# Relation pass of a four-layer GNN kernel: chunk groups reordered, and the per-window transform output moved from PSUM bank 2 to bank 7 with new waits

A Trainium2 kernel in raw Bass, reviewed for correctness before it was run.

## The reference

~~~python
import numpy as np
import jax
import jax.numpy as jnp
def _softmax(x, axis=-1):
    return jax.nn.softmax(x, axis=axis)
def _gelu(x):
    return jax.nn.gelu(x, approximate=True)
def _silu(x):
    return jax.nn.silu(x)
def _sigmoid(x):
    return jax.nn.sigmoid(x)
def _layernorm(x, axis=-1, eps=1e-05):
    m = jnp.mean(x, axis=axis, keepdims=True)
    v = jnp.var(x, axis=axis, keepdims=True)
    return (x - m) / jnp.sqrt(v + eps)
def _scatter_add(tgt, idx, src, axis=0):
    return tgt.at[idx].add(src)
def _segment_sum(src, seg, n):
    return jax.ops.segment_sum(src, seg, n)
kernel_name = 'mk_gnn_preln_d4_gnn_r8_bb3ce4'
def setup_inputs(seed: int=0):
    np.random.seed(seed)
    _w = jnp.asarray
    def _rec_inputs():
        import jax
        import jax.numpy as jnp
        _gk = jax.random.key(seed)
        x = -0.000202 + 1 * jax.random.normal(jax.random.fold_in(_gk, 1), (6250, 64), jnp.float32)
        _s = jax.random.randint(jax.random.fold_in(_gk, 2), (100000,), 0, 6250, jnp.int32)
        _d = jax.random.randint(jax.random.fold_in(_gk, 3), (100000,), 0, 6250, jnp.int32)
        _loop = jnp.arange(6250, dtype=jnp.int32)
        src = jnp.concatenate([_s, _d, _loop])
        dst = jnp.concatenate([_d, _s, _loop])
        _o = jnp.argsort(dst, stable=True)
        src = src[_o]
        dst = dst[_o]
        edge_type_8 = jax.random.randint(jax.random.fold_in(_gk, 13), (206250,), 0, 8, jnp.int32)
        edge_weight = jax.random.uniform(jax.random.fold_in(_gk, 14), (206250,), jnp.float32, 0.0, 1)
        return (x, src, dst, edge_type_8, edge_weight)
    x, src, dst, edge_type_8, edge_weight = _rec_inputs()
    def _L0_gnn_setup():
        import jax, jax.numpy as jnp
        import numpy as np
        N = 12500
        E = 200000
        DIM = 64
        HEADS = 4
        CH = DIM // HEADS
        NEG_SLOPE = 0.2
        LN_EPS = 1e-05
        key = jax.random.key(seed)
        ks = jax.random.split(key, 6)
        x = jax.random.normal(ks[0], (N, DIM), dtype=jnp.float32)
        edge_index = jax.random.randint(ks[1], (2, E), 0, N, dtype=jnp.int64)
        scale = 1.0 / np.sqrt(DIM)
        W = jax.random.normal(ks[2], (DIM, HEADS * CH), dtype=jnp.float32) * scale
        att_src = jax.random.normal(ks[3], (HEADS, CH), dtype=jnp.float32) * scale
        att_dst = jax.random.normal(ks[4], (HEADS, CH), dtype=jnp.float32) * scale
        bias = jnp.zeros((HEADS * CH,), dtype=jnp.float32)
        gamma = jnp.ones((DIM,), dtype=jnp.float32)
        beta = jnp.zeros((DIM,), dtype=jnp.float32)
        return dict(x=x, edge_index=edge_index, W=W, att_src=att_src, att_dst=att_dst, bias=bias, gamma=gamma, beta=beta)
    _L0_gnn_all = _L0_gnn_setup()
    _L0_gnn_in = {k: v for k, v in _L0_gnn_all.items() if k in ('W', 'att_src', 'att_dst', 'bias', 'gamma', 'beta')}
    del _L0_gnn_all
    def _L1_gnn_setup():
        import jax, jax.numpy as jnp
        import numpy as np
        N_NODES = 12500
        N_EDGES = 200000
        D_FEAT = 64
        D_OUT = 64
        key = jax.random.key(seed)
        k1, k2, k3, k4 = jax.random.split(key, 4)
        vertices = jax.random.normal(k1, (N_NODES, D_FEAT), dtype=jnp.float32)
        edges = jax.random.randint(k2, (2, N_EDGES), 0, N_NODES, dtype=jnp.int64)
        weight = jax.random.normal(k3, (D_OUT, D_FEAT), dtype=jnp.float32) * (1.0 / np.sqrt(D_FEAT))
        bias = jax.random.normal(k4, (D_OUT,), dtype=jnp.float32) * 0.01
        return {'vertices': vertices, 'edges': edges, 'weight': weight, 'bias': bias}
    _L1_gnn_all = _L1_gnn_setup()
    _L1_gnn_in = {k: v for k, v in _L1_gnn_all.items() if k in ('weight', 'bias')}
    del _L1_gnn_all
    def _L2_gnn_setup():
        import jax, jax.numpy as jnp
        import numpy as np
        N_NODES = 9375
        N_EDGES = 150000
        IN_DIM = 64
        OUT_DIM = 64
        key = jax.random.key(seed)
        k1, k2, k3, k4, k5, k6 = jax.random.split(key, 6)
        x = jax.random.normal(k1, (N_NODES, IN_DIM), dtype=jnp.float32)
        edge_weight = jax.random.uniform(k2, (N_EDGES,), dtype=jnp.float32)
        W = jax.random.normal(k3, (OUT_DIM, IN_DIM), dtype=jnp.float32) * (1.0 / np.sqrt(IN_DIM))
        b = jax.random.normal(k4, (OUT_DIM,), dtype=jnp.float32) * 0.01
        edge_src = jax.random.randint(k5, (N_EDGES,), 0, N_NODES, dtype=jnp.int32)
        edge_dst = jax.random.randint(k6, (N_EDGES,), 0, N_NODES, dtype=jnp.int32)
        return {'x': x, 'edge_weight': edge_weight, 'W': W, 'b': b, 'edge_src': edge_src, 'edge_dst': edge_dst}
    _L2_gnn_all = _L2_gnn_setup()
    _L2_gnn_in = {k: v for k, v in _L2_gnn_all.items() if k in ('W', 'b')}
    del _L2_gnn_all
    def _L3_gnn_setup():
        import jax, jax.numpy as jnp
        import numpy as np
        N_NODES = 6250
        N_EDGES = 100000
        D_IN, D_HID, D_OUT = (64, 64, 64)
        N_REL, N_BASES = (8, 4)
        def _per_edge_inv_deg(dst, edge_type, n_nodes, n_rel):
            deg = jnp.zeros((n_rel, n_nodes), jnp.float32).at[edge_type, dst].add(1.0)
            return 1.0 / jnp.maximum(deg[edge_type, dst], 1.0)
        def _rgcn_conv(x, src, dst, edge_type, inv_deg, basis, comp, root, bias):
            n_nodes = x.shape[0]
            xs = x[src]
            c = comp[edge_type]
            m = c[:, 0:1] * (xs @ basis[0])
            for b in range(1, basis.shape[0]):
                m = m + c[:, b:b + 1] * (xs @ basis[b])
            agg = jax.ops.segment_sum(m * inv_deg[:, None], dst, num_segments=n_nodes)
            return agg + x @ root + bias
        key = jax.random.key(seed)
        ks = jax.random.split(key, 12)
        x = jax.random.normal(ks[0], (N_NODES, D_IN), dtype=jnp.float32)
        src = jax.random.randint(ks[1], (N_EDGES,), 0, N_NODES)
        dst = jax.random.randint(ks[2], (N_EDGES,), 0, N_NODES)
        edge_index = jnp.stack([src, dst]).astype(jnp.int64)
        edge_type = jax.random.randint(ks[3], (N_EDGES,), 0, N_REL).astype(jnp.int64)
        s = 0.1
        return {'x': x, 'edge_index': edge_index, 'edge_type': edge_type, 'basis1': jax.random.normal(ks[4], (N_BASES, D_IN, D_HID), jnp.float32) * s, 'comp1': jax.random.normal(ks[5], (N_REL, N_BASES), jnp.float32) * s, 'root1': jax.random.normal(ks[6], (D_IN, D_HID), jnp.float32) * s, 'bias1': jnp.zeros((D_HID,), jnp.float32), 'basis2': jax.random.normal(ks[7], (N_BASES, D_HID, D_OUT), jnp.float32) * s, 'comp2': jax.random.normal(ks[8], (N_REL, N_BASES), jnp.float32) * s, 'root2': jax.random.normal(ks[9], (D_HID, D_OUT), jnp.float32) * s, 'bias2': jnp.zeros((D_OUT,), jnp.float32)}
    _L3_gnn_all = _L3_gnn_setup()
    _L3_gnn_in = {k: v for k, v in _L3_gnn_all.items() if k in ('basis1', 'comp1', 'root1', 'bias1', 'basis2', 'comp2', 'root2', 'bias2')}
    del _L3_gnn_all
    return {'x': x, 'src': src, 'dst': dst, 'edge_type_8': edge_type_8, 'edge_weight': edge_weight, 'L0_gnn_W': _L0_gnn_in['W'], 'L0_gnn_att_src': _L0_gnn_in['att_src'], 'L0_gnn_att_dst': _L0_gnn_in['att_dst'], 'L0_gnn_bias': _L0_gnn_in['bias'], 'L0_gnn_gamma': _L0_gnn_in['gamma'], 'L0_gnn_beta': _L0_gnn_in['beta'], 'L1_gnn_weight': _L1_gnn_in['weight'], 'L1_gnn_bias': _L1_gnn_in['bias'], 'L2_gnn_W': _L2_gnn_in['W'], 'L2_gnn_b': _L2_gnn_in['b'], 'L3_gnn_basis1': _L3_gnn_in['basis1'], 'L3_gnn_comp1': _L3_gnn_in['comp1'], 'L3_gnn_root1': _L3_gnn_in['root1'], 'L3_gnn_bias1': _L3_gnn_in['bias1'], 'L3_gnn_basis2': _L3_gnn_in['basis2'], 'L3_gnn_comp2': _L3_gnn_in['comp2'], 'L3_gnn_root2': _L3_gnn_in['root2'], 'L3_gnn_bias2': _L3_gnn_in['bias2']}
def reference(x, src, dst, edge_type_8, edge_weight, L0_gnn_W, L0_gnn_att_src, L0_gnn_att_dst, L0_gnn_bias, L0_gnn_gamma, L0_gnn_beta, L1_gnn_weight, L1_gnn_bias, L2_gnn_W, L2_gnn_b, L3_gnn_basis1, L3_gnn_comp1, L3_gnn_root1, L3_gnn_bias1, L3_gnn_basis2, L3_gnn_comp2, L3_gnn_root2, L3_gnn_bias2):
    import jax
    import jax.numpy as jnp
    def _L0_gnn_ref(x, edge_index, W, att_src, att_dst, bias, gamma, beta):
        import jax, jax.numpy as jnp
        import numpy as np
        N = 12500
        E = 200000
        DIM = 64
        HEADS = 4
        CH = DIM // HEADS
        NEG_SLOPE = 0.2
        LN_EPS = 1e-05
        n = x.shape[0]
        loops = jnp.arange(n, dtype=edge_index.dtype)
        src = jnp.concatenate([edge_index[0], loops])
        dst = jnp.concatenate([edge_index[1], loops])
        h = (x @ W).reshape(n, HEADS, CH)
        a_src = jnp.einsum('nhc,hc->nh', h, att_src)
        a_dst = jnp.einsum('nhc,hc->nh', h, att_dst)
        e = a_src[src] + a_dst[dst]
        e = jax.nn.leaky_relu(e, NEG_SLOPE)
        m = jax.ops.segment_max(e, dst, num_segments=n)
        e = jnp.exp(e - m[dst])
        s = jax.ops.segment_sum(e, dst, num_segments=n)
        alpha = e / (s[dst] + 1e-16)
        msg = h[src] * alpha[:, :, None]
        out = jax.ops.segment_sum(msg, dst, num_segments=n)
        out = out.reshape(n, HEADS * CH) + bias
        y = x + out
        mu = jnp.mean(y, axis=-1, keepdims=True)
        var = jnp.var(y, axis=-1, keepdims=True)
        return (y - mu) / jnp.sqrt(var + LN_EPS) * gamma + beta
    def _L1_gnn_ref(vertices, edges, weight, bias):
        import jax, jax.numpy as jnp
        import numpy as np
        N_NODES = 12500
        N_EDGES = 200000
        D_FEAT = 64
        D_OUT = 64
        n_vertices = vertices.shape[0]
        idx = jnp.arange(n_vertices, dtype=edges.dtype)
        dst = jnp.concatenate([edges[0], idx])
        src = jnp.concatenate([edges[1], idx])
        agg = jax.ops.segment_sum(vertices[src], dst, num_segments=n_vertices)
        deg = jax.ops.segment_sum(jnp.ones_like(dst, dtype=vertices.dtype), dst, num_segments=n_vertices)
        agg = agg * (jnp.clip(deg, 1.0, None) ** (-0.5))[:, None]
        return agg @ weight.T + bias
    def _L2_gnn_ref(x, edge_weight, W, b, edge_src, edge_dst):
        import jax, jax.numpy as jnp
        import numpy as np
        N_NODES = 9375
        N_EDGES = 150000
        IN_DIM = 64
        OUT_DIM = 64
        msgs = x[edge_src] * edge_weight[:, None]
        agg = jax.ops.segment_sum(msgs, edge_dst, num_segments=x.shape[0])
        return agg @ W.T + b
    def _L3_gnn_ref(x, edge_index, edge_type, basis1, comp1, root1, bias1, basis2, comp2, root2, bias2):
        import jax, jax.numpy as jnp
        import numpy as np
        N_NODES = 6250
        N_EDGES = 100000
        D_IN, D_HID, D_OUT = (64, 64, 64)
        N_REL, N_BASES = (8, 4)
        def _per_edge_inv_deg(dst, edge_type, n_nodes, n_rel):
            deg = jnp.zeros((n_rel, n_nodes), jnp.float32).at[edge_type, dst].add(1.0)
            return 1.0 / jnp.maximum(deg[edge_type, dst], 1.0)
        def _rgcn_conv(x, src, dst, edge_type, inv_deg, basis, comp, root, bias):
            n_nodes = x.shape[0]
            xs = x[src]
            c = comp[edge_type]
            m = c[:, 0:1] * (xs @ basis[0])
            for b in range(1, basis.shape[0]):
                m = m + c[:, b:b + 1] * (xs @ basis[b])
            agg = jax.ops.segment_sum(m * inv_deg[:, None], dst, num_segments=n_nodes)
            return agg + x @ root + bias
        src, dst = (edge_index[0], edge_index[1])
        inv_deg = _per_edge_inv_deg(dst, edge_type, x.shape[0], comp1.shape[0])
        h = _rgcn_conv(x, src, dst, edge_type, inv_deg, basis1, comp1, root1, bias1)
        h = jax.nn.relu(h)
        return _rgcn_conv(h, src, dst, edge_type, inv_deg, basis2, comp2, root2, bias2)
    edge_index = jnp.stack([src, dst])
    h = jnp.maximum(_layernorm(x, axis=-1), 0.0)
    x = x + _L0_gnn_ref(h, edge_index, L0_gnn_W, L0_gnn_att_src, L0_gnn_att_dst, L0_gnn_bias, L0_gnn_gamma, L0_gnn_beta)
    h = jnp.maximum(_layernorm(x, axis=-1), 0.0)
    x = x + _L1_gnn_ref(h, edge_index, L1_gnn_weight, L1_gnn_bias)
    h = jnp.maximum(_layernorm(x, axis=-1), 0.0)
    x = x + _L2_gnn_ref(h, edge_weight, L2_gnn_W, L2_gnn_b, src, dst)
    h = jnp.maximum(_layernorm(x, axis=-1), 0.0)
    x = x + _L3_gnn_ref(h, edge_index, edge_type_8, L3_gnn_basis1, L3_gnn_comp1, L3_gnn_root1, L3_gnn_bias1, L3_gnn_basis2, L3_gnn_comp2, L3_gnn_root2, L3_gnn_bias2)
    return x
_drawn_inputs = setup_inputs
def setup_inputs(seed=0):
    import zlib
    import numpy as np
    out = dict(_drawn_inputs(seed))
    spreads = {'L0_gnn_bias': (0.0, 0.1),
     'L0_gnn_gamma': (1.0, 0.2),
     'L0_gnn_beta': (0.0, 0.1),
     'L3_gnn_bias1': (0.0, 0.8),
     'L3_gnn_bias2': (0.0, 2.0)}
    factors = {'L0_gnn_att_dst': 23.013,
     'L1_gnn_bias': 8.0,
     'L2_gnn_b': 54.049,
     'L3_gnn_basis1': 3.805,
     'L3_gnn_comp1': 5.111,
     'L3_gnn_basis2': 5.169,
     'L3_gnn_comp2': 8.0}
    for name, (base, spread) in spreads.items():
        noise = np.random.default_rng([zlib.crc32(name.encode()), seed]).standard_normal(out[name].shape)
        drawn = base * np.exp(spread * noise) if base else spread * noise
        out[name] = jnp.asarray(drawn.astype(out[name].dtype))
    for name, factor in factors.items():
        out[name] = (out[name] * factor).astype(out[name].dtype)
    return out
~~~

## The kernel before

This version failed with a data race:

~~~text
PsumBankConflict: PSUM bank conflict (core 0): DVE READ(PS) and the earlier PE WRITE(PS) both use PSUM bank 2, partitions 0-31, and nothing orders them: the earlier instruction is PE instruction #49044 and engine DVE is only synchronized with PE instructions through #49037. Two engines may not access one 2048-byte PSUM bank within the same 32-partition quadrant at the same time, reads included and whether or not their bytes overlap (here partitions 0-127 on PE and 0-127 on DVE): the bank is one single-ported RAM per partition and the hardware does not arbitrate. On trn2 the NEFF runs to completion and NRT reports TRAINIUM_NC_ERROR_TYPE_PSUM_COLLISION (NRT_EXEC_COMPLETED_WITH_ERR, code 1004), a colliding read can return corrupted data and a colliding Activation or DVE write is mostly dropped; measured for every pairing of a PE write, an Activation read or write and a DVE read or write in one block, clean across quadrants and across banks. Order the two with a semaphore wait, or put them on different banks. (neuron-cc's scheduler fences such pairs, in a pass concourse does not run; Tile serializes the accesses to each PSUM bank.)
Prior Instruction I-8851 :  PE Matmult out=[dt.float32@PS_set+1410:[[4096, 128], [1, 64]]] in=[dt.float32@Wpair_set+192:[[512, 128], [1, 64]], dt.float32@arena_set+11336:[[16384, 128], [1, 128]]] start_tensor_calc=False stop_tensor_calc=True tile_size=(128, 128) tile_position=(0, 0)  update:S[z_out]++1
[cut]
~~~

Parts that the change does not touch are left out, as marked.

~~~python
import concourse.bass as bass
from concourse import mybir
from contextlib import ExitStack
NODES = 6250
EDGES = 206250
DIM = 64
HEADS = 4
CH = DIM // HEADS
RELS = 8
BASES = 4
SLOPE = 0.2
EPS = 1e-5
P = 128
WINDOWS = -(-NODES // P)
TAIL = NODES - (WINDOWS - 1) * P
ROWS = WINDOWS * P
COLS = -(-EDGES // P)
LASTW = WINDOWS - 1
PADNODE = ROWS - 1
assert PADNODE >= NODES
CHUNK = 7
CHUNKS = WINDOWS // CHUNK
assert CHUNK * CHUNKS == WINDOWS
HALVES = (slice(0, 4 * CHUNK), slice(4 * CHUNK, WINDOWS))
PARTS = 3
WIDE = DIM + 2 * HEADS
TW = 3 * WIDE
BIG = 1e30
RANGE = 80.0
NJ = 37
KEYS = 4 * WINDOWS
CPW = WINDOWS + 1
COLV = WINDOWS + 3
GS = (10, 8, 8, 8, 8, 8)
G0 = (0, 10, 18, 26, 34, 42)
NG = len(GS)
assert sum(GS) == CPW
HALF = G0[3]
MC = 3
LAG = 10
BATCHES = ((0, 8), (8, 16), (16, 24), (24, 32), (32, NJ))
NB = len(BATCHES)
NA = NJ - 2
REC = 5
EW = REC * COLV
PADKEY = -1.0e6
STOP = 4
def ring_before(j, ring):
    if j >= ring:
        return True, j - ring
    return False, max(i for i in range(NJ) if i % ring == j % ring)
RS = (8, 8, 8, 4, 8, 8, 6)
R0 = (0, 8, 16, 24, 28, 36, 44)
NR = len(RS)
assert sum(RS) == CPW
SHORT = 3
LONG_BANKS = (0, 1, 6, 7)
PAIR_BANK = tuple(b for n in RS for b in LONG_BANKS[0:n // 2])
NP = CPW // 2
assert len(PAIR_BANK) == NP
TURNED = tuple(min(q for q in range(R0[SHORT + 1] // 2, NP) if PAIR_BANK[q] == b) for b in LONG_BANKS[2:])
HOT_BUFFER = (0, 1, 2, 0, 1, 2, 3)
ROW_BUFFER = (0, 1, 0, 1, 0, 1, 2)
def scatters_before(g, buffers):
    return max(p for p in range(g - NR, g) if buffers[p % NR] == buffers[g]) + 1
def pairs_to_wait(q):
    return max(p for p in range(q - NP, q) if PAIR_BANK[p % NP] == PAIR_BANK[q]) + 1
def is_zero(dx):
    return isinstance(dx, int) and dx == 0
def gnn_stack(nc, x, src, dst, etype, eweight, w0, att_src, att_dst, bias0, gamma0, beta0, w1t, b1, w2t, b2,
              basis1, comp1, root1, bias1, basis2, comp2, root2, bias2, out):
    f32, i32, bf16 = mybir.dt.float32, mybir.dt.int32, mybir.dt.bfloat16
    ALU, ACT, AX = mybir.AluOpType, mybir.ActivationFunctionType, mybir.AxisListType
    t0 = nc.dram_tensor("rows_l0", (ROWS, WIDE), f32, kind="Internal").ap()
    td = nc.dram_tensor("rows_dst", (ROWS, 8), f32, kind="Internal").ap()
    th = [None] + [nc.dram_tensor(f"rows_h{n}", (ROWS, DIM), f32, kind="Internal").ap() for n in range(1, 5)]
    hots = nc.dram_tensor("hots", (WINDOWS, P, CPW * P), bf16, kind="Internal").ap()
    codes = nc.dram_tensor("codes", (WINDOWS, 2, CPW, P), bf16, kind="Internal").ap()
    ctx = ExitStack()
    with ctx:
        def sb(name, shape, dt=f32):
            return ctx.enter_context(nc.sbuf_tensor(name, shape, dt))
        def sem(name):
            return ctx.enter_context(nc.semaphore(name))
        X = sb("X", [P, WINDOWS, DIM])
        Hn = sb("Hn", [P, WINDOWS, DIM])
        Y = sb("Y", [P, WINDOWS, WIDE])
        agg = sb("agg", [P, WINDOWS, WIDE])
        tmp = sb("tmp", [P, WINDOWS, DIM])
        Hp = sb("Hp", [P, WINDOWS, TW], bf16)
        st = sb("st", [P, 3, WINDOWS])
# ... lines 92 to 103 left out
        WCOLS = WIDE + 2 * DIM + 2 * (RELS + 1) * DIM
        Wparts = sb("Wparts", [P, PARTS, WCOLS], bf16)
        WSTART = [0, WIDE, WIDE + DIM, WIDE + 2 * DIM, WIDE + 2 * DIM + (RELS + 1) * DIM]
# ... lines 107 to 140 left out
        ARENA = 65536
        arena = sb("arena", [P, ARENA // 4])
        PS = ctx.enter_context(nc.psum_tensor("PS", [P, 8 * 512], f32))
# ... lines 144 to 168 left out
        HTN = 2 * CHUNK * 2 * P
# ... lines 170 to 172 left out
        ECOLS = COLS + NJ
# ... lines 174 to 179 left out
        E = cv.take(NJ * (EW + 4), bf16).rearrange("p (j c) -> p j c", j=NJ)
        cv.at = max(cv.at, raw_at + 3 * 6464)
        small_at = cv.at
        OK = Hp[:, :, :].rearrange("p w c -> p (w c)")[:, 0:NJ * KEYS].rearrange("p (j k) -> p j k", k=KEYS)
        CU = at_first[:, 0:(NJ - 1) * KEYS // 2].bitcast(bf16).rearrange("p (j k) -> p j k", k=KEYS)
        OS = tmp[:, :, :].rearrange("p w c -> p (w c)")[:, 0:NJ * P // 2].bitcast(bf16).rearrange(
            "p (j n) -> p j n", n=P)
        OCOL = cv.take(NJ * COLV, bf16).rearrange("p (j c) -> p j c", c=COLV)
        junk = cv.take(4 * KEYS, bf16).rearrange("p (r k) -> p r k", r=4)
        keym4, colv4, slot4 = (cv.take(NJ * 4, bf16).rearrange("p (j t) -> p j t", t=4) for _ in range(3))
        XO = cv.take(NJ * 2, bf16).rearrange("p (j t) -> p j t", t=2)
# ... lines 191 to 206 left out
        OC = rc.take(WINDOWS * MC * P, bf16)[0:32].rearrange("p (w c) -> p w c", w=WINDOWS)
# ... lines 208 to 212 left out
        BC = [cv.take(2 * GS[0] * P, bf16) for _ in range(3)]
        OT = [cv.take(2 * GS[0] * P, bf16) for _ in range(3)]
        ODb = [cv.take(GS[a] * P, bf16).rearrange("p (k n) -> p k n", n=P) for a in range(3)]
        OD = [None] + [cv.take(GS[1] * P).rearrange("p (k n) -> p k n", n=P) for _ in range(2)]
        WV = DIM + HEADS
# ... lines 218 to 220 left out
            "p (k a c t) -> p k a c t", a=PARTS, c=WV, t=2)[:, :, :, :, 1]
        mx = [cv.take(GS[0] * HEADS).rearrange("p (k c) -> p k c", c=HEADS) for _ in range(2)]
        cdw = cv.take(CPW * 4, bf16).rearrange("p (k t) -> p k t", t=4)
        OM = cv.take(MC * P).rearrange("p (m n) -> p m n", m=MC)
        Gm = cv.take(MC * WIDE).rearrange("p (m c) -> p m c", m=MC)
        Dm = cv.take(MC * 8).rearrange("p (m c) -> p m c", m=MC)
        Wm = cv.take(MC * WV).rearrange("p (m c) -> p m c", m=MC)
        ztab = cv.take(PARTS * WIDE, bf16).rearrange("p (a c) -> p a c", a=PARTS)
        cv = Carve()
        w_OT = [cv.take(GS[0] * P, bf16) for _ in range(3)]
        w_OD = [cv.take(GS[0] * P).rearrange("p (k n) -> p k n", n=P) for _ in range(3)]
        w_OB = [cv.take(GS[1] * P, bf16).rearrange("p (k n) -> p k n", n=P) for _ in range(3)]
        Wq = [cv.take(GS[0] * DIM).rearrange("p (k c) -> p k c", c=DIM) for _ in range(3)]
        W3q = [cv.take(GS[1] * PARTS * DIM).rearrange("p (k a c) -> p k a c", a=PARTS, c=DIM) for _ in range(3)]
        Wup = [v.rearrange("p k a c -> p (k a c)").bitcast(bf16)
               .rearrange("p (k a c t) -> p k a c t", a=PARTS, c=DIM, t=2)[:, :, :, :, 1] for v in W3q]
        w_cdw = cv.take(CPW * 4, bf16).rearrange("p (k t) -> p k t", t=4)
        w_OM = cv.take(MC * P).rearrange("p (m n) -> p m n", m=MC)
        w_Gm = cv.take(MC * DIM).rearrange("p (m c) -> p m c", m=MC)
        w_Wm = cv.take(MC * DIM).rearrange("p (m c) -> p m c", m=MC)
        cv = Carve()
        CD = [cv.take(GS[0] * P, bf16).rearrange("p (k n) -> p k n", n=P) for _ in range(3)]
        CS = [cv.take(GS[0] * P, bf16).rearrange("p (k n) -> p k n", n=P) for _ in range(3)]
        AB = [cv.take(GS[0] * P, bf16) for _ in range(3)]
        ccs, ccd = (cv.take(CPW * 4, bf16).rearrange("p (k t) -> p k t", t=4) for _ in range(2))
        c_OM = cv.take(MC * P, bf16).rearrange("p (m n) -> p m n", m=MC)
        CV = DIM + 1
        c_Gm = cv.take(MC * DIM).rearrange("p (m c) -> p m c", m=MC)
        c_Rm = cv.take(MC * DIM).rearrange("p (m c) -> p m c", m=MC)
        CW = PARTS * DIM + 1
        c_W3m = cv.take(MC * CW, bf16).rearrange("p (m c) -> p m c", m=MC)
        cv = Carve()
        rOT = [cv.take(GS[g] * P, bf16) for g in range(NG)]
        RO = [cv.take(n * 2 * P, bf16).rearrange("p (k n) -> p k n", n=2 * P) for n in (8, 8, 8, 6)]
        RW = PARTS * DIM
        SW = RW + 1
        RG = [cv.take(n * (RW + 2), bf16).rearrange("p (k c) -> p k c", c=RW + 2) for n in (8, 8, 6)]
        r_cdw = cv.take(CPW * 4, bf16).rearrange("p (k t) -> p k t", t=4)
        r_OM = cv.take(MC * 2 * P, bf16).rearrange("p (m n) -> p m n", m=MC)
        r_Gm = cv.take(MC * DIM).rearrange("p (m c) -> p m c", m=MC)
        r_Rm = cv.take(MC * DIM).rearrange("p (m c) -> p m c", m=MC)
        r_W3m = cv.take(MC * (RW + 2), bf16).rearrange("p (m c) -> p m c", m=MC)
        Zs = cv.take(RELS * DIM).rearrange("p (r c) -> p r c", r=RELS)
        Zh = cv.take(RW, bf16)
        ZT = cv.take(RELS // 2 * P).rearrange("p (j n) -> p j n", n=P)
        ZTh = cv.take(2 * P, bf16).rearrange("p (b n) -> p b n", b=2)
        cv = Carve(2 * HTN)
        qsrc, qdst, qtyp, qew, qrel = (cv.take(COLS) for _ in range(5))
        qidx = cv.take(STOP * 2, i32).rearrange("p (s a) -> p s a", s=STOP)
        qG = cv.take(WIDE)
        qD = cv.take(8)
        qS = cv.take(P, bf16)
        qW = cv.take(RELS * DIM)
        qR = cv.take(RELS * DIM)
        q3 = cv.take(PARTS * RELS * DIM, bf16).rearrange("p (a c) -> p a c", a=PARTS)
        qx = cv.take(16)
        q8 = cv.take(8)
        late_at = cv.at
        qZ = cv.take(RELS * DIM).rearrange("p (r c) -> p r c", r=RELS)
        qZp = cv.take((RELS + 1) * RW, bf16).rearrange("p (r c) -> p r c", r=RELS + 1)
        qZT = cv.take((RELS + 1) * 2 * P, bf16).rearrange("p (r b n) -> p r b n", r=RELS + 1, b=2)
        qSf, qSn = cv.take(P), cv.take(P)
        qDg = cv.take(HEADS * P).rearrange("p (h e) -> p h e", h=HEADS)
        qIi = cv.take(HEADS * P).rearrange("p (h e) -> p h e", h=HEADS)
        rc = Carve(late_at)
        qI = [rc.take(COLS, i32) for _ in range(2)]
        s_load, s_edges, s_x, s_xtail = sem("s_load"), sem("s_edges"), sem("s_x"), sem("s_xtail")
        s_dstrow = sem("s_dstrow")
        s_wts, s_wts3, s_wr = sem("s_wts"), sem("s_wts3"), sem("s_wr")
        s_const, s_pool, s_dve = sem("s_const"), sem("s_pool"), sem("s_dve")
# ... lines 291 to 315 left out
        f_mg, f_mstep, f_mmx, f_mexp, f_misc, f_codes = (sem(n) for n in (
            "f_mg", "f_mstep", "f_mmx", "f_mexp", "f_misc", "f_codes"))
        r_oh, r_gath, r_ev, r_scat, r_sum = (sem(n) for n in (
            "r_oh", "r_gath", "r_ev", "r_scat", "r_sum"))
        z_free, z_s, z_hi, z_t, z_tc, z_out, z_done = (sem(n) for n in (
            "z_free", "z_s", "z_hi", "z_t", "z_tc", "z_out", "z_done"))
        q_load, q_idx, q_in, q_mm, q_ei, q_eo = (sem(n) for n in ("q_load", "q_idx", "q_in", "q_mm", "q_ei", "q_eo"))
        q_gath = [[sem(f"q{n}_gath{s}") for s in range(STOP)] for n in range(6)]
        q_zp, q_zt, q_zc, q_zo = sem("q_zp"), sem("q_zt"), sem("q_zc"), sem("q_zo")
        KINDS = ("attention", "count", "weight", "relation", "relation")
        NN = WINDOWS * NG
        NNR = WINDOWS * NR
# ... lines 328 to 343 left out
        def _(sp):
# ... lines 345 to 380 left out
            def load_codes():
                sp.wait_ge(s_begin, 1)
                def body(dx, first):
                    for g in range(NG):
                        sp.wait_ge(f_oht, dx * NG + g + 1)
# ... lines 386 to 389 left out
                        if g >= 3:
                            keep(dx, g - 3)
                        elif not first:
                            keep(dx - 1, g + 3)
                body(0, True)
# ... lines 395 to 401 left out
            EARLY = (0, 3, NG, NG)
            def load_hots(order, dx, first, groups):
                o = order - 2
                for g in groups:
                    if order == 1:
                        sp.wait_ge(f_gath, dx * NG + (2 * NN + g + 1))
                    elif not (first and o == 0):
                        sp.wait_ge(r_gath, dx * (CPW // 2) + (o * WINDOWS * (CPW // 2) + (G0[g] + GS[g] - CPW) // 2))
                    to = w_OT[g % 3] if order == 1 else rOT[g]
# ... lines 411 to 438 left out
        def _(pool):
# ... lines 440 to 466 left out
            PA, PC = 26, 3
# ... lines 468 to 634 left out
            for n in (3, 4):
# ... lines 636 to 639 left out
                with pool.Else():
                    gather_few(r_Gm, th[n], 0)
                    pool.wait_ge(f_mg, 16 * (n + 2) * MC)
                    mlink(pool.memset(r_W3m[:, :, RW:SW], 1.0))
                    split_few(r_Gm, r_Rm, r_W3m, DIM, DIM, 2 * DIM, 0)
        @block.scalar
        def _(act):
# ... lines 647 to 742 left out
            with act.Else():
                exponents(0, 0)
                one_hots_whole(0, 0)
                def attend(dx, first, last):
                    for g in range(NG):
                        if g < NG - 1:
                            exponents(dx, g + 1)
                            one_hots_whole(dx, g + 1)
                        elif not last:
                            exponents(dx + 1, 0)
                            one_hots_whole(dx + 1, 0)
                        if first and g == 3:
                            act.wait_ge(f_mmx, 2)
                            act.activation(Wm[:, :, DIM:WV], Dm[:, :, 0:HEADS], ACT.Exp).then_inc(f_mexp, 1)
# ... lines 757 to 817 left out
            for n in (3, 4):
                o = n - 3
                act.wait_ge(s_begin, n + 1)
                with act.If(runs < 2):
                    def gathered(dx, g):
                        n = scatters_before(g, ROW_BUFFER)
                        for i in range(RS[g] // 2):
                            q = R0[g] // 2 + i
                            act.wait_ge(r_gath, dx * NP + (o * WINDOWS * NP + q + 1))
                            if i == 0 and not (is_zero(dx) and o == 0 and n < 1):
                                act.wait_ge(r_scat, dx * NR + (o * NNR + n))
                            act.activation(RG[ROW_BUFFER[g]][:, 2 * i:2 * i + 2, 0:RW],
                                           ps[PAIR_BANK[q]][:, 0:2 * RW].rearrange("p (k c) -> p k c", k=2), ACT.Copy).then_inc(r_ev, 1)
                    def own_rows(dx):
                        act.activation(Zh, Hp[:, bass.ds(dx, 1), 0:RW].rearrange("p w c -> p (w c)"),
                                       ACT.Copy).then_inc(z_hi, 1)
                    def turned_sums(dx, b):
# ... lines 835 to 837 left out
                        else:
                            act.activation(ZTh.rearrange("p b n -> p (b n)"), psb[7][:, 0:2 * P], ACT.Copy).then_inc(z_tc, 1)
                    def relate(dx, first, last):
                        for g in range(NR):
                            if g < NR - 1:
                                gathered(dx, g + 1)
                            elif not last:
                                gathered(dx + 1, 0)
                            if not first:
                                if g == 0:
                                    own_rows(dx - 1)
                                if g == SHORT - 1:
                                    turned_sums(dx - 1, 0)
                                    turned_sums(dx - 1, 1)
# ... lines 852 to 862 left out
        def _(pe):
# ... lines 864 to 900 left out
            pe.wait_ge(s_keys, 1)
            def prefix(dx, j, first):
                if j % 8 == 0:
                    pe.wait_ge(k_oh, dx * NB + j // 8 + 1)
                if j > 1:
                    pe.wait_ge(k_cum, dx * NA + j - 1)
                here, i = ring_before(j, 4)
                if here or not first:
                    pe.wait_ge(k_rank, dx * NJ + (i + 5 if here else i + 5 - NJ))
                to = ps[j % 4][:, 0:KEYS]
# ... lines 911 to 1105 left out
            def weigh_edges():
                def body(dx, first, last):
                    for i in range(3):
                        come = i < 2 or not last
                        to_come = (dx, i + 1) if i < 2 else (dx + 1, 0)
                        if come:
# ... lines 1112 to 1115 left out
                        if i > 0:
                            scatter_parts(dx, i - 1)
                        elif not first:
                            scatter_parts(dx - 1, 2)
                pe.sem_inc(b_scat, 3)
# ... lines 1121 to 1161 left out
                            last = pe.matmul(ps[6][:, 0:v], c_OM[:, m, :], c_W3m[:, m, a * DIM:a * DIM + v], start=False,
                                             stop=(m == MC - 1 and a == 2))
                    last.then_inc(f_sum, 1)
            pe.wait_ge(s_begin, 2)
            with pe.If(runs > 1):
                add_all(2, DIM + 1)
            with pe.Else():
                build(0, 0)
                def count(dx, last):
                    for g in range(NG):
                        if g < NG - 1:
                            build(dx, g + 1)
                        elif not last:
                            build(dx + 1, 0)
                        apply(dx, g)
                with pe.Fori(0, LASTW) as d:
                    count(d, False)
                count(LASTW, True)
            turn(1)
            pe.wait_ge(s_begin, 3)
            pe.wait_ge(s_hparts, 8)
            with pe.If(runs > 1):
                add_all(3, WIDE)
            with pe.Else():
                weigh_edges()
            turn(2)
            for n in (3, 4):
                o = n - 3
                pe.wait_ge(s_begin, n + 1)
                pe.wait_ge(s_hparts, 12 + 2 * o)
                with pe.If(runs > 1):
                    add_all(n + 1, RELS * DIM)
                with pe.Else():
                    def gather_rows(dx, g, i):
                        q = R0[g] // 2 + i
                        hot = max(h for h in range(NG) if G0[h] <= 2 * q)
                        if 2 * q == G0[hot]:
                            pe.wait_ge(f_hot[hot], dx * 16 + ((o + 1) * WINDOWS + 1) * 16)
                        if not (is_zero(dx) and pairs_to_wait(q) < 1 and o == 0):
                            pe.wait_ge(r_ev, dx * NP + (o * WINDOWS * NP + pairs_to_wait(q)))
                        if q in TURNED and not (is_zero(dx) and o == 0):
                            pe.wait_ge(z_tc, dx * 2 + (o * WINDOWS * 2 - 1 + TURNED.index(q)))
                        for c in (2 * q, 2 * q + 1):
                            rhs = Hp[:, c, 0:RW] if c < WINDOWS else \
                                Hp[:, bass.ds(dx, 1), 0:RW].rearrange("p w c -> p (w c)")
                            last = pe.matmul(ps[PAIR_BANK[q]][:, (c % 2) * RW:(c % 2 + 1) * RW],
                                             rOT[hot][:, (c - G0[hot]) * P:(c - G0[hot] + 1) * P], rhs, start=True, stop=True)
                        last.then_inc(r_gath, 1)
                    def scatter_typed(one_hot, rows_of, starts, stops):
                        for b in range(2):
                            for q in range(4):
                                last = pe.matmul(ps[2 + q][:, b * SW:b * SW + SW - o],
                                                 one_hot[32 * q:32 * q + 32, b * P:(b + 1) * P],
                                                 rows_of[32 * q:32 * q + 32, 0:SW - o], start=(starts and b == 0),
                                                 stop=(stops and b == 1))
                        return last
                    def scatter_rows(dx, g, i):
                        pe.wait_ge(r_ev, dx * NP + (o * WINDOWS * NP + R0[g] // 2 + i + 1))
                        if i == 0:
                            pe.wait_ge(r_oh, dx * NR + (o * NNR + g + 1))
                        if i == 0 and g == 0:
                            pe.wait_ge(z_free, dx + (o * WINDOWS + 1))
                        for k in (2 * i, 2 * i + 1):
                            last = scatter_typed(RO[HOT_BUFFER[g]][:, k, :], RG[ROW_BUFFER[g]][:, k, :],
                                                 g == 0 and k == 0, False)
                        if i == RS[g] // 2 - 1:
                            last.then_inc(r_scat, 1)
                    def scatter_few(dx):
                        pe.wait_ge(f_misc, n + 1)
                        pe.wait_ge(f_ohm, dx + (n * WINDOWS + 1))
                        for m in range(MC):
                            last = scatter_typed(r_OM[:, m, :], r_W3m[:, m, :], False, m == MC - 1)
                        last.then_inc(r_sum, 1)
                    def turn_sums(dx, b):
                        if b == 0:
                            pe.wait_ge(z_s, dx + (o * WINDOWS + 1))
                            for j in range(RELS // 2):
                                last = pe.transpose(ps[6][:, j * P:(j + 1) * P],
                                                    Zs[:, 2 * j:2 * j + 2, :].rearrange("p r c -> p (r c)"), ident[:, :])
                        else:
                            pe.wait_ge(z_hi, dx + (o * WINDOWS + 1))
                            for half in range(2):
                                last = pe.transpose(psb[7][:, half * P:(half + 1) * P],
                                                    Zh[:, (1 - half) * DIM:(3 - half) * DIM], identb[:, :])
                        last.then_inc(z_t, 1)
                    def transform(dx):
                        out_at = ps[2][:, 2 * SW:2 * SW + DIM]
                        pe.wait_ge(z_tc, dx * 2 + (o * WINDOWS * 2 + 2))
                        pe.wait_ge(z_done, dx + (o * WINDOWS + 1))
                        for a in range(PARTS):
                            pe.matmul(out_at, ZTh[:, a // 2, :],
                                      Wparts[:, a, WSTART[3 + o] + RELS * DIM:WSTART[3 + o] + (RELS + 1) * DIM],
                                      start=(a == 0), stop=False)
                        for j in range(RELS // 2):
                            last = pe.matmul(out_at, ZT[:, j, :], Wpair[:, o, j, :], start=False,
                                             stop=(j == RELS // 2 - 1))
                        last.then_inc(z_out, 1)
                    def relate(dx, first, second, last):
                        for g in range(NR):
                            if g == 0 and not (first or second):
                                transform(dx - 2)
                            if g < NR - 1:
                                for i in range(RS[g + 1] // 2):
                                    gather_rows(dx, g + 1, i)
                            elif not last:
                                for i in range(RS[0] // 2):
                                    gather_rows(dx + 1, 0, i)
                            if g == SHORT - 1 and not first:
                                pe.wait_ge(r_ev, dx * NP + (o * WINDOWS * NP + R0[SHORT] // 2))
                                turn_sums(dx - 1, 0)
                                turn_sums(dx - 1, 1)
                            for i in range(RS[g] // 2):
                                scatter_rows(dx, g, i)
                        scatter_few(dx)
                    for i in range(RS[0] // 2):
                        gather_rows(0, 0, i)
                    relate(0, True, False, False)
                    relate(1, False, True, False)
                    with pe.Fori(2, LASTW) as d:
                        relate(d, False, False, False)
                    relate(LASTW, False, False, True)
                    transform(LASTW - 1)
                    for b in range(2):
                        turn_sums(LASTW, b)
                    transform(LASTW)
        @block.vector
        def _(dve):
            done = [0]
            def link(ins):
                done[0] += 1
                ins.then_inc(s_dve, 1)
                dve.wait_ge(s_dve, done[0])
            def bc(a, n):
                return a[:, :, None].to_broadcast((*a.shape, n)) if len(a.shape) == 2 else \
                    a[:, :, :, None].to_broadcast((*a.shape, n))
            def along(n, m=WINDOWS):
                return rows[:, n, :][:, None, :].to_broadcast((P, m, DIM))
# ... lines 1299 to 1500 left out
            def cumulate(dx, j):
                if j == 1 or j % 8 == 0:
                    dve.wait_ge(k_oh, dx * NB + j // 8 + 1)
                if j > 1:
# ... lines 1505 to 1688 left out
            def every_edge(n, kind, v):
                dve.tensor_copy(qrel, qsrc if kind == "count" else qdst)
                settle()
                with dve.Fori(0, WINDOWS) as w:
# ... lines 1693 to 1742 left out
                    if kind == "relation":
                        o = n - 4
                        per = inv[:, bass.ds(w, 1), :].rearrange("p w r -> p (w r)")
                        dve.tensor_tensor(qZ, qZ, bc(per, DIM), ALU.mult)
                        dve.tensor_copy(qZp[:, RELS, :], Hp[:, bass.ds(w, 1), 0:RW].rearrange("p w c -> p (w c)"))
                        settle()
                        dve.tensor_copy(qZp[:, 0:RELS, DIM:2 * DIM], qZ)
# ... lines 1750 to 1803 left out
            def turned_one_hots(dx, g):
                dve.wait_ge(f_bc[g % 3], dx * 32 + (g // 3 + 1) * 16)
                if g >= 3 or not is_zero(dx):
                    dve.wait_ge(f_kept[g % 3], dx * 32 + g // 3 * 16)
                dve.wait_ge(f_gath, dx * NG + g + 1)
# ... lines 1809 to 1811 left out
            def attention_pass(ofs):
# ... lines 1813 to 1852 left out
                def few(dx):
                    dve.tensor_tensor(OM, iota[:, 0:P][:, None, :].to_broadcast((P, MC, P)),
                                      bc(mrel[:, bass.ds(dx, 1), :].rearrange("p w c -> p (w c)"), P),
                                      ALU.is_equal).then_inc(f_ohm, 1)
                def body(dx, first, last):
                    for g in range(NG):
                        weigh(dx, g)
# ... lines 1860 to 1868 left out
                        elif not last:
                            scores(dx + 1, 0)
                            one_hots(dx + 1, 0)
                        if g == 2 and not first:
                            evict(dx - 1, 1)
                        if g == 3:
                            few(dx)
                            if first:
                                dve.wait_ge(f_mmx, 1)
                                dve.tensor_tensor(Dm[:, :, 0:HEADS], Dm[:, :, 0:HEADS], Dm[:, :, HEADS:8],
# ... lines 1879 to 1895 left out
            def weight_pass(ofs):
# ... lines 1897 to 1935 left out
                def few(dx):
                    dve.tensor_tensor(w_OM, iota[:, 0:P][:, None, :].to_broadcast((P, MC, P)),
                                      bc(mrel[:, bass.ds(dx, 1), :].rearrange("p w c -> p (w c)"), P),
                                      ALU.is_equal).then_inc(f_ohm, 1)
                def body(dx, first, last):
                    for i in range(3):
                        one_hots(dx, i, False)
                        if i < 2 or not last:
                            to_come = (dx, i + 1) if i < 2 else (dx + 1, 0)
                            one_hots(*to_come, True)
                            if i == 1 and not first:
                                evict_parts(dx - 1)
                            weigh(*to_come)
                        rest(dx, i)
                        if i == 0 and not first:
                            evict(dx - 1, 1)
                        if i == 0:
# ... lines 1953 to 1967 left out
            OFS = [0]
# ... lines 1969 to 1993 left out
            def count_pass(ofs):
# ... lines 1995 to 2006 left out
                def few(dx):
                    dve.tensor_tensor(c_OM, iota[:, 0:P][:, None, :].to_broadcast((P, MC, P)),
                                      bc(msrel[:, bass.ds(dx, 1), :].rearrange("p w c -> p (w c)"), P),
                                      ALU.is_equal).then_inc(f_ohm, 1)
                def body(dx, first):
                    for g in range(NG):
                        one_hots(dx, g)
                        if g == 1 and not first:
                            evict(dx - 1)
                        if g == 3:
# ... lines 2017 to 2047 left out
            link(dve.reciprocal(inv[:, :, :], inv[:, :, :]))
            dve.wait_ge(s_table, 16 * 4)
            for ws in HALVES:
                dve.tensor_copy(Hn[:, ws, :], wide[:, ws, :]).then_inc(s_h, 1)
            split_h()
            link(dve.tensor_tensor(X[:, :, :], X[:, :, :], along(4), ALU.add))
            center_turned(2)
            def relation_pass(o, ofs):
                def one_hots(dx, g):
                    n = scatters_before(g, HOT_BUFFER)
                    if g == 0:
                        if not is_zero(dx):
                            dve.wait_ge(r_oh, dx * NR + o * NNR)
                        flink(dve.tensor_copy(r_cdw, fours(cdtA3[:, bass.ds(dx, 1), :].rearrange("p w c -> p (w c)"))))
                    if not (is_zero(dx) and o == 0 and n < 1):
                        dve.wait_ge(r_scat, dx * NR + (o * NNR + n))
                    compare(RO[HOT_BUFFER[g]][:, 0:RS[g], :], iotab1, r_cdw[:, R0[g]:R0[g] + RS[g], :]).then_inc(r_oh, 1)
                def take_sums(dx):
                    dve.wait_ge(r_sum, dx + (o * WINDOWS + 1))
                    per = inv[:, bass.ds(dx, 1), :].rearrange("p w r -> p (w r)")
                    if o == 0:
                        met = PS[:, 2 * 512:6 * 512].rearrange("p (q x) -> p q x", q=4)[:, :, RW:RW + SW + 1:SW]
                        dve.tensor_scalar(per.rearrange("p (q b) -> p q b", b=2), met, 1.0, None, ALU.max)
                    sums = PS[:, 2 * 512:6 * 512].rearrange("p (q x) -> p q x", q=4)[:, :, 0:2 * SW] \
                        .rearrange("p q (b x) -> p q b x", b=2)[:, :, :, 0:RW].rearrange("p q b (a c) -> p q b c a", a=PARTS)
                    flink(dve.tensor_reduce(Zs.rearrange("p (q b) c -> p q b c", b=2), sums, AX.X, ALU.add))
                    dve.sem_inc(z_free, 1)
                    if o == 0:
                        flink(dve.reciprocal(per, per))
                    dve.tensor_tensor(Zs, Zs, bc(per, DIM), ALU.mult).then_inc(z_s, 1)
                def take_out(dx):
                    dve.wait_ge(z_out, dx + (o * WINDOWS + 1))
                    dve.tensor_copy(agg[:, bass.ds(dx, 1), 0:DIM].rearrange("p w c -> p (w c)"),
                                    ps[2][:, 2 * SW:2 * SW + DIM]).then_inc(z_done, 1)
                def few(dx):
                    for m in range(MC):
                        for b, bit in enumerate((m_b0, m_b1)):
                            last = dve.tensor_scalar(r_OM[:, m, b * P:(b + 1) * P], iotab[:, 0:P],
                                                     mrel[:, bass.ds(dx, 1), m:m + 1].rearrange("p w c -> p (w c)"),
                                                     bit[:, m:m + 1], ALU.is_equal, ALU.mult)
                    last.then_inc(f_ohm, 1)
                def body(dx, first, second, last):
                    for g in range(NR):
                        if g == 0 and not first:
                            take_sums(dx - 1)
                        if g < NR - 2:
                            one_hots(dx, g + 2)
                        elif not last:
                            one_hots(dx + 1, g + 2 - NR)
                        if g == 2 and not (first or second):
                            take_out(dx - 2)
                        if g == 3:
                            few(dx)
                links = 3 - o
                at[0], at[1] = ofs, 0
                one_hots(0, 0)
                one_hots(0, 1)
                at[0], at[1] = ofs + 1, 0
                body(0, True, False, False)
                at[0], at[1] = ofs + 2, 0
                body(1, False, True, False)
                with dve.Fori(2, LASTW) as d:
                    at[0], at[1] = d * links + (ofs + 2 - links), 0
                    body(d, False, False, False)
                at[0], at[1] = LASTW * links + (ofs + 2 - links), 0
                body(LASTW, False, False, True)
                take_out(LASTW - 1)
                take_sums(LASTW)
                if o == 0:
                    link(dve.tensor_tensor(X[:, :, :], X[:, :, :], along(6), ALU.add))
                take_out(LASTW)
                dve.wait_ge(z_done, o * WINDOWS + WINDOWS + 1)
            scale_relu()
            dve.sem_inc(s_th, 1)
            for n in (3, 4):
                dve.sem_inc(s_begin, 1)
                with dve.If(runs > 1):
                    every_edge(n + 1, "relation", RELS * DIM)
                with dve.Else():
                    if n == 3:
                        dve.memset(RG[0][:, :, RW:SW], 1.0)
                        dve.memset(RG[1][:, :, RW:SW], 1.0)
                        dve.memset(RG[2][:, :, RW:SW], 1.0).then_inc(z_free, 1)
                        dve.sem_inc(z_done, 1)
                    relation_pass(n - 3, OFS[n])
                if n == 3:
# ... lines 2134 to 2141 left out
_INS = ['x', 'src', 'dst', 'edge_type_8', 'edge_weight', 'L0_gnn_W', 'L0_gnn_att_src', 'L0_gnn_att_dst',
# ... lines 2143 to 2145 left out
def kernel(**inputs):
# ... lines 2147 to 2156 left out
    for name in _INS:
# ... lines 2158 to 2168 left out
        args.append(nc.dram_tensor(f"in_{name}", a.shape, _mybir.dt.from_np(a.dtype), kind="ExternalInput").ap())
    args.append(nc.dram_tensor("out_x", (NODES, DIM), _mybir.dt.float32, kind="ExternalOutput").ap())
# ... lines 2171 to 2174 left out
~~~

## The change

The relation pass overlaps three windows: rows of window dx are gathered and scattered, sums of dx-1 are turned, and dx-2 is transformed. The transform output leaves bank 2, which the Vector engine reads for the typed sums, and goes to bank 7. Group 1 now has six chunks and skips bank 7, so the output can sit there from the start of a window until the Vector engine copies it out. The short group becomes group 4, the Vector copy moves to the head of the window, and waits on `r_ev` and `z_done` order the shared bank.

~~~diff
--- before.py
+++ after.py
@@ -48,14 +48,15 @@
 def ring_before(j, ring):
     if j >= ring:
         return True, j - ring
     return False, max(i for i in range(NJ) if i % ring == j % ring)
-RS = (8, 8, 8, 4, 8, 8, 6)
-R0 = (0, 8, 16, 24, 28, 36, 44)
+RS = (8, 6, 8, 8, 4, 8, 8)
+R0 = (0, 8, 14, 22, 30, 34, 42)
 NR = len(RS)
 assert sum(RS) == CPW
-SHORT = 3
+SHORT = 4
 LONG_BANKS = (0, 1, 6, 7)
+OUT_TAKEN = R0[2] // 2 + 3
 PAIR_BANK = tuple(b for n in RS for b in LONG_BANKS[0:n // 2])
 NP = CPW // 2
 assert len(PAIR_BANK) == NP
 TURNED = tuple(min(q for q in range(R0[SHORT + 1] // 2, NP) if PAIR_BANK[q] == b) for b in LONG_BANKS[2:])
@@ -250,12 +251,12 @@
         CW = PARTS * DIM + 1
         c_W3m = cv.take(MC * CW, bf16).rearrange("p (m c) -> p m c", m=MC)
         cv = Carve()
         rOT = [cv.take(GS[g] * P, bf16) for g in range(NG)]
-        RO = [cv.take(n * 2 * P, bf16).rearrange("p (k n) -> p k n", n=2 * P) for n in (8, 8, 8, 6)]
+        RO = [cv.take(8 * 2 * P, bf16).rearrange("p (k n) -> p k n", n=2 * P) for _ in range(4)]
         RW = PARTS * DIM
         SW = RW + 1
-        RG = [cv.take(n * (RW + 2), bf16).rearrange("p (k c) -> p k c", c=RW + 2) for n in (8, 8, 6)]
+        RG = [cv.take(8 * (RW + 2), bf16).rearrange("p (k c) -> p k c", c=RW + 2) for _ in range(3)]
         r_cdw = cv.take(CPW * 4, bf16).rearrange("p (k t) -> p k t", t=4)
         r_OM = cv.take(MC * 2 * P, bf16).rearrange("p (m n) -> p m n", m=MC)
         r_Gm = cv.take(MC * DIM).rearrange("p (m c) -> p m c", m=MC)
         r_Rm = cv.take(MC * DIM).rearrange("p (m c) -> p m c", m=MC)
@@ -1191,15 +1192,17 @@
                 pe.wait_ge(s_hparts, 12 + 2 * o)
                 with pe.If(runs > 1):
                     add_all(n + 1, RELS * DIM)
                 with pe.Else():
-                    def gather_rows(dx, g, i):
+                    def gather_rows(dx, g, i, first=False, second=False):
                         q = R0[g] // 2 + i
                         hot = max(h for h in range(NG) if G0[h] <= 2 * q)
                         if 2 * q == G0[hot]:
                             pe.wait_ge(f_hot[hot], dx * 16 + ((o + 1) * WINDOWS + 1) * 16)
                         if not (is_zero(dx) and pairs_to_wait(q) < 1 and o == 0):
                             pe.wait_ge(r_ev, dx * NP + (o * WINDOWS * NP + pairs_to_wait(q)))
+                        if q == OUT_TAKEN and not (first or second):
+                            pe.wait_ge(z_done, dx + o * WINDOWS)
                         if q in TURNED and not (is_zero(dx) and o == 0):
                             pe.wait_ge(z_tc, dx * 2 + (o * WINDOWS * 2 - 1 + TURNED.index(q)))
                         for c in (2 * q, 2 * q + 1):
                             rhs = Hp[:, c, 0:RW] if c < WINDOWS else \
@@ -1239,16 +1242,16 @@
                                 last = pe.transpose(ps[6][:, j * P:(j + 1) * P],
                                                     Zs[:, 2 * j:2 * j + 2, :].rearrange("p r c -> p (r c)"), ident[:, :])
                         else:
                             pe.wait_ge(z_hi, dx + (o * WINDOWS + 1))
+                            pe.wait_ge(z_done, dx + (o * WINDOWS + 1))
                             for half in range(2):
                                 last = pe.transpose(psb[7][:, half * P:(half + 1) * P],
                                                     Zh[:, (1 - half) * DIM:(3 - half) * DIM], identb[:, :])
                         last.then_inc(z_t, 1)
                     def transform(dx):
-                        out_at = ps[2][:, 2 * SW:2 * SW + DIM]
+                        out_at = ps[7][:, 0:DIM]
                         pe.wait_ge(z_tc, dx * 2 + (o * WINDOWS * 2 + 2))
-                        pe.wait_ge(z_done, dx + (o * WINDOWS + 1))
                         for a in range(PARTS):
                             pe.matmul(out_at, ZTh[:, a // 2, :],
                                       Wparts[:, a, WSTART[3 + o] + RELS * DIM:WSTART[3 + o] + (RELS + 1) * DIM],
                                       start=(a == 0), stop=False)
@@ -1258,12 +1261,13 @@
                         last.then_inc(z_out, 1)
                     def relate(dx, first, second, last):
                         for g in range(NR):
                             if g == 0 and not (first or second):
+                                pe.wait_ge(r_ev, dx * NP + (o * WINDOWS * NP + R0[1] // 2))
                                 transform(dx - 2)
                             if g < NR - 1:
                                 for i in range(RS[g + 1] // 2):
-                                    gather_rows(dx, g + 1, i)
+                                    gather_rows(dx, g + 1, i, first, second)
                             elif not last:
                                 for i in range(RS[0] // 2):
                                     gather_rows(dx + 1, 0, i)
                             if g == SHORT - 1 and not first:
@@ -2077,9 +2081,9 @@
                     dve.tensor_tensor(Zs, Zs, bc(per, DIM), ALU.mult).then_inc(z_s, 1)
                 def take_out(dx):
                     dve.wait_ge(z_out, dx + (o * WINDOWS + 1))
                     dve.tensor_copy(agg[:, bass.ds(dx, 1), 0:DIM].rearrange("p w c -> p (w c)"),
-                                    ps[2][:, 2 * SW:2 * SW + DIM]).then_inc(z_done, 1)
+                                    ps[7][:, 0:DIM]).then_inc(z_done, 1)
                 def few(dx):
                     for m in range(MC):
                         for b, bit in enumerate((m_b0, m_b1)):
                             last = dve.tensor_scalar(r_OM[:, m, b * P:(b + 1) * P], iotab[:, 0:P],
@@ -2089,14 +2093,14 @@
                 def body(dx, first, second, last):
                     for g in range(NR):
                         if g == 0 and not first:
                             take_sums(dx - 1)
+                            if not second:
+                                take_out(dx - 2)
                         if g < NR - 2:
                             one_hots(dx, g + 2)
                         elif not last:
                             one_hots(dx + 1, g + 2 - NR)
-                        if g == 2 and not (first or second):
-                            take_out(dx - 2)
                         if g == 3:
                             few(dx)
                 links = 3 - o
                 at[0], at[1] = ofs, 0
~~~

## The check

The check is the build for the chip, then a run in the instruction-level simulator with its race detector on. The run must end, and the outputs must be finite and agree with the reference within bounds. The ways it can end:

A. it passes
B. a data race: two accesses to the same memory (SBUF, PSUM or DRAM) that nothing orders, a PSUM bank conflict among them
C. a semaphore race: a wait that different increments can meet, or an increment or clear that is not ordered with a wait and can change what the wait sees
D. deadlock or hang: instructions wait on each other for ever, whether the build finds the cycle, the simulator stops, or the run times out
E. NaN or inf turns up in an output or on the way
F. wrong values: finite, but they differ from the reference by more than the check allows
G. a read of memory that was never written or still holds another tile's data, or an access out of bounds
H. the build refuses the kernel: no space, an operand or instruction that the hardware rules do not allow, or a check of the builder such as low-precision accumulation
I. the chip stops the program with an error

## The review, before the run

**Tables.** `RS` sums to 50 = `CPW`, and every start in `R0` is even. Per group `PAIR_BANK` is 0,1,6,7 / 0,1,6 / 0,1,6,7 / 0,1,6,7 / 0,1 / 0,1,6,7 / 0,1,6,7, so NP = 25. Bank 7 serves pairs 3, 10, 14, 20 and 24. `OUT_TAKEN` = 7+3 = 10, the first bank-7 pair after 3. `TURNED` = (19, 20).

**Old conflict.** `take_sums(dx-1)` reads banks 2-5 while PE ran `transform(dx-2)` into bank 2. `out_at = ps[7][:, 0:DIM]` removes that overlap. `scatter_rows` still waits on `z_free` before it rewrites banks 2-5.

**Bank 7 over one steady trip (least trusted place).**
- Pair 3 of dx is gathered at the end of trip dx-1, after pair 24 is evicted.
- `transform(dx-2)` waits `r_ev` ≥ dx·25+4, so ScalarE has finished reading pair 3. Its `z_tc` wait covers the earlier transpose.
- `take_out(dx-2)` reads after `z_out`.
- Pair 10 waits `z_done` ≥ dx + o·49. The count starts at 1, so after `take_out(k)` it is k+2+o·49. With k = dx-2 this matches exactly.
- Pair 14 waits for the eviction of pair 10.
- The turn waits `r_ev` ≥ 15, which covers pairs 13 and 14, and the same `z_done` value. Pair 20 waits `z_tc`.
- ScalarE's later reads follow PE writes that themselves followed the Vector read.

**Removed wait in `transform`.** The previous output was already taken, because pair 10 of trip dx-1 waited for `take_out(dx-3)`. The seven matmuls run back to back with one start, so no other start lands inside the group.

**First trips.** Trips 0 and 1 run no transform, and `first`/`second` skip the pair-10 wait. In trip 1 the turn of window 0 needs `z_done` ≥ 1+o·49. That is the initial increment for o=0 and the final count 50 for o=1.

**Tail.** The last `scatter_rows` waits `r_ev` for pair 24, so `transform(LASTW-1)` finds bank 7 free. `turn_sums(LASTW, 1)` needs `z_done` ≥ 49+o·49, reached by `take_out(LASTW-1)`. The Vector engine does that copy before `take_sums(LASTW)`, in the order PE needs.

**Deadlock.**
- The Vector engine blocks at the head of trip dx on `z_out`. PE's transform there needs only ScalarE's eviction of group 0, done at ScalarE's last step of dx-1, and `z_tc` from trip dx-1.
- That eviction needs `r_scat` ≥ 7·dx-2, which is group 4 of dx-1 and already scattered.
- At step 3 ScalarE evicts pairs 15 and 16 before waiting on the turn. PE gathers those pairs before it turns, and pairs 0-14 were drained at ScalarE's step 2. No cycle appears.

**SBUF.** `RO` and `RG` now hold eight chunks in every buffer, which the eight-chunk last group needs. The carve grows by 1,024+768 bytes to about 47 KiB of the 64 KiB arena. The ones column of all three `RG` buffers is set before `z_free`. The moved buffers overlap only earlier-pass storage, which is finished before `s_begin`.

**Other buffers.**
- `Zs` is rewritten only after `r_sum`, which follows the turn.
- `Zh` is rewritten only after ScalarE has waited for the turn to finish.
- `ZT` and `ZTh` are rewritten after a `z_t` that follows the transform reading them.
- `r_OM` is rewritten after `r_sum`.
- `HOT_BUFFER` and `ROW_BUFFER` waits depend on group numbers, not sizes.

**Semaphores.** `z_done` is raised only by the Vector engine, in order. The `flink` count per trip is unchanged, since `take_out` has none. `f_hot` waits fall on pairs 0, 5, 9, 13, 17 and 21, all reached.

**Numerics.** The chunks are only regrouped; the products and their accumulation order by chunk are the same. What remains is that the prior version stopped before its outputs could be compared, and some ScalarE tail lines are not shown.

A 0.86, B 0.05, C 0.02, D 0.03, E 0.005, F 0.02, G 0.005, H 0.008, I 0.002

Forecast: A.

## The result

The version passed the check. It also gave the right result on a Trainium2 chip.

## Why

**What the earlier failure fixes.** The reported PE write went to `PS_set+1410` and raised `z_out`. Since 1410 = 2·512 + 386 and `2 * SW` = 386, it is the last matmul of `transform` in its old place in bank 2. `take_out` waits on `z_out`, so the unordered DVE read must be in `take_sums`, which waits only on `r_sum`. The gap from #49037 to #49044 is seven, and `transform` issues 3 + 4 matmuls right after `scatter_few`. That fits if neither waits nor loop instructions are numbered, which the message does not say.

By reading, the old layout had a second conflict. `take_out` read bank 2 at step 2 while `scatter_rows` wrote that bank. No message shows it.

**Cure.** `out_at = ps[7][:, 0:DIM]` takes the output out of banks 2-5. While `take_sums(dx-1)` reads those, PE touches only banks 0, 1, 6 and 7 until `z_free` lets the next scatter start.

**Bank 7 before the write.** Pair 3 of window dx is already in bank 7 when `transform(dx - 2)` comes up. `pe.wait_ge(r_ev, dx * NP + (o * WINDOWS * NP + R0[1] // 2))` asks for four evictions of that window, pair 3 included. The `scatter_rows` waits of the same window come later in PE order and could not stand in. A count of 3 would have let `transform` write bank 7 while ScalarE could still be reading it (not run).

**Bank 7 after the write.** Group 1 has three pairs on banks 0, 1 and 6, so the next user is pair 10. It waits `z_done` ≥ dx + 49·o. The count starts at 1 and `take_out(k)` brings it to k + 2 + 49·o, so k = dx-2 meets the wait exactly. One less would admit the gather before the copy (not run).

**Place of `take_out`.** On PE, pair 10 is gathered in step 1, ahead of `scatter_rows(dx, 1, i)`. On DVE, the old place of `take_out(dx - 2)` was step 2, behind `one_hots(dx, 4)`, which waits `r_scat` ≥ 7·dx + 2 + 343·o, that is, group 1 scattered. Left there, DVE would wait for PE's group 1 scatter while PE, at pair 10, waits for DVE's `z_done`: a cycle (not run). At the head of the trip the copy needs only `take_sums(dx-1)`, whose `r_sum` PE has already raised, and `z_out` from PE's step 0.

**Wait removed from `transform`.** The output of window dx-3 was taken before pair 10 of trip dx-1. Window 0 has no predecessor in its pass. Between passes, `dve.wait_ge(z_done, o * WINDOWS + WINDOWS + 1)` precedes the `s_begin` increment PE waits for, so the second pass cannot write bank 7 under the last copy of the first.

**Turns and tail.** The transposes into bank 7 follow an `r_ev` wait for 15 evictions, and pair 20 waits for the copy through `z_tc`. At the end `take_out(LASTW - 1)` stands before `take_sums(LASTW)`, so `z_s` and `z_done` both follow the copy. The `z_done` wait inside `turn_sums` looks redundant in steady trips.

**Accumulation.** The seven matmuls of `transform` are consecutive on PE, so no other start clears their bank's bits midway. Products and chunk order are unchanged.

**Buffers.** Group 6 now has eight chunks and uses `RO[3]` and `RG[2]`; both were six long and were enlarged. Left at six, its last pair would have indexed past them (not run).

**Not settled.** No run leaves out a single added wait, so each one's need rests on reading.

## On a chip

A simulator pass with its race detector covers the orderings the run met but not the chip's timing; here that gap is narrowed by the report that the version gave the right result on a Trainium2 chip. That a collision would show there as status 1004 or wrong data is what the Trainium skill's "PSUM — Partial Sum Buffer" states; nothing shown says how many chip runs were made.

## The review in hindsight

The forecast was right. The deciding step was the count "after `take_out(k)` it is k+2+o·49. With k = dx-2 this matches exactly", together with "`transform(dx-2)` waits `r_ev` ≥ dx·25+4". These two close bank 7 on both sides of the transform's write. The review also identified the cause of the earlier failure correctly.

There is one real gap and one loose sentence. For bank 7 the boundary between the two passes was checked only for the turn in trip 1. The first gather into bank 7 of the second pass comes earlier and is ordered by the `z_done` wait before `s_begin`, a link the review does not name. "The previous output was already taken, because pair 10 of trip dx-1 waited" does not by itself cover the first transform of a pass, since trip 1 skips that wait; it holds because window 0 has no predecessor in its pass and `s_begin` separates the passes, and the count 50 that the review gives for the turn in trip 1 orders it too.

The deadlock section clears the new order but does not say why the copy had to move ahead of `one_hots(dx, 4)`. The `r_scat` wait in that call would have shown it.

## What to carry to other kernels

When an output moves to another PSUM bank, list every user of that bank over one full trip in each engine's order, and close both the access before the new write and the one after the new read with a counted wait. The Trainium skill's "PSUM — Partial Sum Buffer" says two engines collide per bank and quadrant even on disjoint columns, so a free column range in a bank that another engine reads is not a free place. When a wait is added on one engine, check what stands ahead of the matching increment on the other, and then check the first trips, the tail and the boundary between passes separately.
